# A change to a kernel

A Trainium2 kernel in raw Bass. Each change is traced through the code before it is run; then its result is given, and at the end why.

## The inputs

From the reference program:

~~~python
kernel_name = 'mk_cond_seq_d1_seqx_r2_8b4419'
_drawn_inputs = setup_inputs
def setup_inputs(seed: int=0):
    np.random.seed(seed)
    _w = jnp.asarray
    def _rec_inputs():
        import jax
        import jax.numpy as jnp
        _rk = jax.random.key(seed)
        x = -0.0003929 + 0.9999 * jax.random.normal(jax.random.fold_in(_rk, 1), (4, 1024, 512), jnp.float32)
        _lenS = 1024 - jax.random.randint(jax.random.fold_in(_rk, 7), (4,), 0, max(1, 1024 // 4) + 1, jnp.int32)
        _lenS2 = 1024 - jax.random.randint(jax.random.fold_in(_rk, 8), (4,), 0, max(1, 1024 // 4) + 1, jnp.int32)
        cond_256 = -0.0209273 + 1.04763 * jax.random.normal(jax.random.fold_in(_rk, 11), (4, 128), jnp.float32)
        return (x, cond_256)
    x, cond_256 = _rec_inputs()
    def _L0_cond_setup():
        import jax, jax.numpy as jnp
        import numpy as np
        EPS = 1e-06
        def act_quant(x):
            scale = 127.0 / jnp.clip(jnp.max(jnp.abs(x), axis=-1, keepdims=True), 1e-05, None)
            return jnp.clip(jnp.round(x * scale), -128.0, 127.0) / scale
        def weight_quant(w):
            scale = 1.0 / jnp.clip(jnp.mean(jnp.abs(w)), 1e-05, None)
            return jnp.clip(jnp.round(w * scale), -1.0, 1.0) / scale
        key = jax.random.key(seed)
        k0, k1, k2, k3, k4 = jax.random.split(key, 5)
        B, S, D, FF, C = (4, 2048, 512, 2048, 128)
        return {'x': jax.random.normal(k0, (B, S, D), jnp.float32), 'cond': jax.random.normal(k1, (B, C), jnp.float32), 'norm_w': jax.random.normal(k2, (D, C), jnp.float32) * 0.02, 'up_w': jax.random.normal(k3, (2 * FF, D), jnp.float32) * 0.02, 'down_w': jax.random.normal(k4, (D, FF), jnp.float32) * 0.02}
    _L0_cond_all = _L0_cond_setup()
    _L0_cond_in = {k: v for k, v in _L0_cond_all.items() if k in ('norm_w', 'up_w', 'down_w')}
    del _L0_cond_all
    return {'x': x, 'cond_256': cond_256, 'L0_cond_norm_w': _L0_cond_in['norm_w'], 'L0_cond_up_w': _L0_cond_in['up_w'], 'L0_cond_down_w': _L0_cond_in['down_w']}
def setup_inputs(seed=0):
    import zlib
    import numpy as np
    out = dict(_drawn_inputs(seed))
    spreads = {}
    factors = {}
    for name, (base, spread) in spreads.items():
        noise = np.random.default_rng([zlib.crc32(name.encode()), seed]).standard_normal(out[name].shape)
        drawn = base * np.exp(spread * noise) if base else spread * noise
        out[name] = jnp.asarray(drawn.astype(out[name].dtype))
    for name, factor in factors.items():
        out[name] = (out[name] * factor).astype(out[name].dtype)
    return out
~~~

## The kernel

This version passes the check below. Parts that the changes do not touch are left out, as marked.

~~~python
import math
from contextlib import ExitStack
import concourse.bass as bass
from concourse import mybir
P = 128
ALU = mybir.AluOpType
ACT = mybir.ActivationFunctionType
F32 = mybir.dt.float32
I32 = mybir.dt.int32
FP16 = mybir.dt.float16
BF16 = mybir.dt.bfloat16
AX = mybir.AxisListType
ROUND = 1.5 * 2.0 ** 23
EXPONENT = 0x7F800000
RSQRT_SEED = 0x5F3759DF
W_TOP = 2.0 ** 14
X_TOP = 2.0 ** 8
EPS = 1e-6
QMAX = 127.0
CLIP = 1e-5
OA22, OA11, OA12, OS1, OS2, OS3, OS4 = range(7)
XB11, XT1, XT2, XT3, XB21, XB22, XN4 = range(7)
NOP = 7
# ... lines 24 to 32 left out
):
    T, D = x_rows.shape
    NB, _, cols = x_cols.shape
    C, B = cond_t.shape
    J = up_t.shape[0]
    KT = D // P
    TB = T // NB
    HB = TB // 2
    TT = TB // P
    WJ = 2 * KT * P
    WO = NOP * 2 * P
    WA = 3 * 2 * P
    WS = 4 * 2 * P
    XO = NOP * 2 * HB
    PER_B = NB // B
    DC = WJ // D
    ND = J // DC
    NJ = NB * J
    LS = 4
    RS = 3
    NV = 3
    NG = 2
    assert C == P and TB == 512 and D == 512 and cols == KT * TB and J == 16 and WJ == DC * D and NB == 8
    x_rows = x_rows.rearrange("(b p i) d -> b p (i d)", p=P, i=TT)
    out = out.rearrange("(b p i) d -> b p (i d)", p=P, i=TT)
    Q_ORDER = [*range(2, J), 0, 1]
    Q_AT = {j: k for k, j in enumerate(Q_ORDER)}
    Q_FIRST = 3
    Q_COUNT = (2, 1, 1) * 4
    def h_home(b, j):
        return J + j if j < 2 and b % 2 == 1 else j
    with ExitStack() as ctx:
        def sb(name, shape, dt):
            return ctx.enter_context(nc.sbuf_tensor(name, shape, dt))
        def sem(name):
            return ctx.enter_context(nc.semaphore(name))
        lo_dram = nc.dram_tensor("w_lo_dram", [J, P, WO], FP16, kind="Internal").ap()
        w_hi = sb("w_hi", [P, J * WO], FP16)
        w_lo = sb("w_lo", [P, LS * WO], FP16)
        w_unscale = sb("w_unscale", [P, J], F32)
        dw = sb("dw", [P, J * D], BF16)
        sums = sb("sums", [P, 2 * WS], F32)
        xt = sb("xt", [P, KT, TB], F32)
        xs = sb("xs", [P, 2, D], F32)
        res = sb("res", [P, 2, D], F32)
        ta = sb("ta", [P, 2, HB], F32)
        tb = sb("tb", [P, 2, HB], F32)
        x_hi = sb("x_hi", [P, 2 * XO], FP16)
        x_lo = sb("x_lo", [P, 2 * XO], FP16)
        g = sb("g", [P, 3, TB], F32)
        p5 = sb("p5", [P, 2, HB], F32)
        h = sb("h", [P, (J + 2) * TB], F32)
        h_max = sb("h_max", [P, TB], F32)
        q = sb("q", [P, J * TB], BF16)
        raw = [q[:, k * 4 * TB:(k + 1) * 4 * TB].bitcast(F32) for k in range(RS)]
        junk = [q[:, 12 * TB + k * WJ:12 * TB + (k + 1) * WJ] for k in range(2)]
        down_raw = [sums[:, k * WJ:(k + 1) * WJ] for k in range(2)]
        xs_first = h[:, 8 * TB:12 * TB]
        zeros = h[:, 15 * TB:16 * TB].bitcast(BF16)[:, 0:TB]
        q_last = w_hi[:, 0:J * TB].bitcast(BF16)
        norm_sb = ta[:].rearrange("p a n -> p (a n)")
        res_late = [ta[:].rearrange("p a n -> p (a n)"), tb[:].rearrange("p a n -> p (a n)"),
                    *[xt[:, k, :] for k in range(KT)]]
        cond_sb = sb("cond_sb", [P, B], F32)
        cs_raw = sb("cs_raw", [P, KT * B], F32)
        cs = sb("cs", [P, KT * B], F32)
        cs_unscale = sb("cs_unscale", [P, 1], F32)
        peak = sb("peak", [P, 3], F32)
# ... lines 101 to 105 left out
        ms = sb("ms", [P, TT], F32)
        rs = sb("rs", [P, TT], F32)
        rs_t = sb("rs_t", [P, TT], F32)
        row_max = sb("row_max", [P, TT], F32)
        row_rec = sb("row_rec", [P, TT], F32)
        row_scale = sb("row_scale", [P, TT], F32)
        dequant = sb("dequant", [P, 2, TT], F32)
        d_sums = sb("d_sums", [P, ND], F32)
# ... lines 114 to 119 left out
        ps_v = ctx.enter_context(nc.psum_tensor("ps_v", [P, NV, TB], F32))
        ps_g = ctx.enter_context(nc.psum_tensor("ps_g", [P, NG, TB], F32))
        ps_y = ctx.enter_context(nc.psum_tensor("ps_y", [P, 2, TB], F32))
        ps_m = ctx.enter_context(nc.psum_tensor("ps_m", [P, TB], F32))
# ... lines 124 to 157 left out
        d_step = sem("d_step")
        d_scale_ready = sem("d_scale_ready")
        d_pass = sem("d_pass")
        dw_ready = sem("dw_ready")
        sumsq_first = sem("sumsq_first")
        sumsq_ready = sem("sumsq_ready")
        rs_step = sem("rs_step")
        rs_ready = sem("rs_ready")
        rs_rows = sem("rs_rows")
        xn_ready = sem("xn_ready")
        t_ready = sem("t_ready")
        x_hi_ready = sem("x_hi_ready")
        x_lo_ready = sem("x_lo_ready")
        pair_ready = sem("pair_ready")
        pair_copied = sem("pair_copied")
        u2_ready = sem("u2_ready")
        g_seeded = sem("g_seeded")
        u3_ready = sem("u3_ready")
        v2_ready = sem("v2_ready")
# ... lines 177 to 183 left out
        row_step = sem("row_step")
        scale_ready = sem("scale_ready")
        dequant_ready = sem("dequant_ready")
        scale_rows = sem("scale_rows")
        scaled_ready = sem("scaled_ready")
        q_ready = sem("q_ready")
        round_step = sem("round_step")
        q_act_ready = sem("q_act_ready")
        y_ready = sem("y_ready")
        y_done = sem("y_done")
        RS_STEPS = 11
        def spread_rs_at(c):
            return J // 2 + 1 if c == 1 else (c - 1) * J
        def rsqrt_at(c):
            return J // 2 if c == 1 else J if c == 2 else (c - 2) * J + 11
        def squares_at(c, i):
            return 3 + i if c == 1 else 12 + i if c == 2 else (c - 2) * J + 6 + i
        def xs_tile(c, i):
            return (c - 1) * TT + i
        def y_tile(c, i):
            return c * TT + i
        def operand(k):
            return {
                XB11: xt[:, 0:2, 0:HB],
                XT1: ta[:],
                XT2: tb[:],
                XT3: xt[:, 0:2, HB:TB],
                XB21: xt[:, 2:4, 0:HB],
                XB22: xt[:, 2:4, HB:TB],
                XN4: ta[:],
            }[k]
        block = ctx.enter_context(nc.Block())
        @block.sync
        def _(sp):
            def load_up(j):
                if j >= RS:
                    sp.wait_ge(wa_ready, j - RS + 1)
                    sp.wait_ge(s_step, 4 * (j - RS + 1))
                sp.dma_start(raw[j % RS], up_t[j]).then_inc(up_loaded[j % RS], 16)
            def store_lo(j):
                sp.wait_ge(ws_ready, j + 1)
                sp.dma_start(lo_dram[j], w_lo[:, (j % LS) * WO:(j % LS + 1) * WO]).then_inc(lo_stored[j % LS], 16)
            def load_lo(n):
                j = n % J
                sp.wait_ge(val_ready, n - LS + 1)
                sp.wait_ge(lo_stored[n % LS], 16 * (J // LS))
                sp.dma_start(w_lo[:, (n % LS) * WO:(n % LS + 1) * WO], lo_dram[j]).then_inc(lo_loaded[n % LS], 16)
            def load_xt(c):
                if c >= 1:
                    sp.wait_ge(x_lo_ready, NOP * c)
                sp.dma_start(xt[:].rearrange("p k n -> p (k n)"), x_cols[c]).then_inc(xt_loaded, 16)
            def load_xs(c, i):
                t = xs_tile(c, i)
                if t >= 2:
                    sp.wait_ge(sumsq_ready, t - 1)
                sp.dma_start(xs[:, t % 2, :], x_rows[c][:, i * D:(i + 1) * D]).then_inc(xs_loaded[t % 2], 16)
            def load_late(k):
                c, i = divmod(NB * TT - 6 + k, TT)
                sp.dma_start(res_late[k], x_rows[c][:, i * D:(i + 1) * D]).then_inc(late_loaded[k], 16)
            def store_late(k):
                u = NB * TT - 6 + k
                c, i = divmod(u, TT)
                sp.wait_ge(y_done, u + 1)
                sp.dma_start(out[c][:, i * D:(i + 1) * D], res_late[k]).then_inc(late_stored, 16)
            def load_res(c, i):
                u = y_tile(c, i)
                if u >= 2:
                    sp.wait_ge(y_stored[u % 2], 16 * (u // 2))
                sp.dma_start(res[:, u % 2, :], x_rows[c][:, i * D:(i + 1) * D]).then_inc(res_loaded[u % 2], 16)
            def store_y(c, i):
                u = y_tile(c, i)
                sp.wait_ge(y_done, u + 1)
                sp.dma_start(out[c][:, i * D:(i + 1) * D], res[:, u % 2, :]).then_inc(y_stored[u % 2], 16)
            def load_down_sum(k):
                if k < 2:
                    sp.wait_ge(ws_ready, J)
                else:
                    sp.wait_ge(d_summed, k - 1)
                sp.dma_start(down_raw[k % 2], down_t[:, k * WJ:(k + 1) * WJ]).then_inc(down_sum_loaded[k % 2], 16)
            def load_down(k):
                if k < 2:
                    sp.wait_ge(d_summed, ND - 1 + k)
                else:
                    sp.wait_ge(dw_ready, k - 1)
                sp.dma_start(down_raw[k % 2], down_t[:, k * WJ:(k + 1) * WJ]).then_inc(down_loaded[k % 2], 16)
# ... lines 269 to 277 left out
            for n in range(NJ):
# ... lines 279 to 291 left out
                if b == 1:
                    if j < 2:
                        load_down_sum(2 * j + 4)
                        load_down_sum(2 * j + 5)
                    if j == 2:
                        load_down(0)
                        load_down(1)
                    if 5 <= j < 5 + ND - 2:
                        load_down(j - 3)
                if j == 0 and 1 <= b < NB - 1:
                    load_xt(b + 1)
                for c in range(1, NB):
                    for i in range(TT):
                        if xs_tile(c, i) >= 2 and n == squares_at(c, i) - 1:
                            load_xs(c, i)
                if b >= 1 and j in (12, 13):
                    load_res(b - 1, j - 12)
                if b >= 2 and j < 4:
                    if j in (1, 2):
                        load_res(b - 2, j + 1)
                    store_y(b - 2, j)
                if b == NB - 1 and j in (4, 5, 6):
                    if j == 4:
                        sp.wait_ge(x_lo_ready, NOP * NB)
                    load_late(2 * (j - 4))
                    load_late(2 * (j - 4) + 1)
                if n + 3 >= J and n + 3 < NJ:
                    load_lo(n + 3)
            store_y(NB - 2, 0)
# ... lines 321 to 327 left out
        def _(pe):
            def product(n, op, xop, bank, half, start=False):
# ... lines 330 to 333 left out
                to = bank[:, half * HB:(half + 1) * HB]
                for kt in range(2):
                    wh = ((j * NOP + op) * 2 + kt) * P
                    wl = (((n % LS) * NOP + op) * 2 + kt) * P
                    xa = (((b % 2) * NOP + xop) * 2 + kt) * HB
                    hi, lo = x_hi[:, xa:xa + HB], x_lo[:, xa:xa + HB]
# ... lines 340 to 343 left out
            def first_pair(n):
                b, j = divmod(n, J)
                if b == 0:
                    pe.wait_ge(wa_ready, j + 1)
                else:
                    pe.wait_ge(lo_loaded[n % LS], 16 * ((n - J) // LS + 1))
                if n >= NV:
# ... lines 351 to 356 left out
            def second(n):
                pe.wait_ge(pair_copied, 2 * (n + 1))
                product(n, OS2, XT2, ps_v[:, n % NV, :], 0).then_inc(u2_ready, 1)
            def third(n):
                pe.wait_ge(g_seeded, n + 1)
                product(n, OS3, XT3, ps_v[:, n % NV, :], 0).then_inc(u3_ready, 1)
            def gates(n):
                bank = ps_g[:, n % NG, :]
                product(n, OA12, XB21, bank, 0)
                product(n, OS4, XB22, bank, 1).then_inc(gate_ready, 1)
            def fourth(n):
                pe.wait_ge(v2_ready, n + 1)
                product(n, OA22, XN4, ps_v[:, n % NV, :], 0).then_inc(val_ready, 1)
            def turn(k, column):
                return pe.transpose(ps_y[:, 1, k * P:(k + 1) * P], column.to_broadcast([P, P]), ident[:])
            def turn_peak(j):
                pe.wait_ge(w_clamped, j + 1)
                if j >= 1:
                    pe.wait_ge(w_step, 2 * j - 1)
                turn(j % 2, peak[:, j % 2:j % 2 + 1]).then_inc(w_rows, 1)
            def spread_rs(c):
                pe.wait_ge(rs_ready, c + 1)
                if c >= 1:
                    pe.wait_ge(xn_ready, c * KT)
                if c >= 3:
                    pe.wait_ge(scaled_ready, (c - 2) * J)
                for i in range(TT):
                    last = pe.transpose(ps_m[:, i * P:(i + 1) * P], rs[:, i:i + 1].to_broadcast([P, P]), ident[:])
                last.then_inc(rs_rows, 1)
            def turn_max(b):
                pe.wait_ge(h_max_ready, (b + 1) * J)
                pe.wait_ge(xn_ready, min(b + 3, NB) * KT)
                pe.wait_ge(scaled_ready, b * J)
                for i in range(TT):
                    last = pe.transpose(ps_m[:, i * P:(i + 1) * P], h_max[:, i * P:(i + 1) * P], ident[:])
                last.then_inc(max_rows, 1)
            def spread_scale(b):
                pe.wait_ge(scale_ready, b + 1)
                for i in range(TT):
                    last = pe.transpose(ps_m[:, i * P:(i + 1) * P], row_scale[:, i:i + 1].to_broadcast([P, P]), ident[:])
                last.then_inc(scale_rows, 1)
            def down(b, i):
                if i == 0:
                    pe.wait_ge(q_ready, (b + 1) * J)
                    if b == 0:
                        pe.wait_ge(dw_ready, ND)
                if y_tile(b, i) >= 2:
                    pe.wait_ge(y_done, y_tile(b, i) - 1)
                for j in range(J):
                    last = pe.matmul(ps_y[:, i % 2, :], q[:, j * TB + i * P:j * TB + (i + 1) * P],
                                     dw[:, j * D:(j + 1) * D], start=(j == 0), stop=(j == J - 1))
                last.then_inc(y_ready, 1)
            pe.wait_ge(consts_loaded, 32)
            for kt in range(KT):
                last = pe.matmul(ps_y[:, 0, kt * B:(kt + 1) * B], norm_sb[:, kt * P:(kt + 1) * P], cond_sb[:],
                                 start=True, stop=True)
            last.then_inc(cs_matmul, 1)
            pe.wait_ge(zeros_ready, 1)
            for k in range(NG):
                pe.matmul(ps_g[:, k, :], zeros[:, 0:P], zeros, start=True, stop=True)
            pe.wait_ge(ident_ready, 2)
            pe.wait_ge(cs_peak, 1)
            turn(2, peak[:, 2:3]).then_inc(cs_rows, 1)
            pe.wait_ge(cs_step, 2)
            turn_peak(0)
            spread_rs(0)
            turn_peak(1)
            for n in range(NJ + 1):
                b, j = divmod(n, J)
                if n < NJ:
                    first_pair(n)
                if n >= 1:
                    third(n - 1)
                    gates(n - 1)
                if b == 0 and j + 2 < J:
                    turn_peak(j + 2)
                if n < NJ:
                    second(n)
                if n >= 1:
                    fourth(n - 1)
                if n == NJ:
                    break
                if n == J + 4:
                    pe.wait_ge(d_sum_ready, 1)
                    turn(3, d_sum[:]).then_inc(d_rows, 1)
                if 1 <= b and j == 2:
                    spread_scale(b - 1)
                for c in range(1, NB):
                    if n == spread_rs_at(c):
                        spread_rs(c)
                if b >= 2 and j < 3:
                    down(b - 2, j + 1)
                if b >= 1 and j == J - 1:
                    down(b - 1, 0)
                if 1 <= b and j == 1:
                    turn_max(b - 1)
            down(NB - 2, 1)
            turn_max(NB - 1)
            down(NB - 2, 2)
            spread_scale(NB - 1)
            down(NB - 2, 3)
            banks = [ps_v[:, 0, :], ps_v[:, 1, :], ps_v[:, 2, :], ps_g[:, 0, :]]
            def last_down(j, i):
                return pe.matmul(banks[i], q_last[:, j * TB + i * P:j * TB + (i + 1) * P],
                                 dw[:, j * D:(j + 1) * D], start=(j == 0), stop=(j == J - 1))
            def quantized(j):
                if j % 2 == 0:
                    pe.wait_ge(q_ready, (NB - 1) * J + j // 2 + 1)
                else:
                    pe.wait_ge(q_act_ready, (j + 1) // 2)
            for j in range(J - 4):
# ... lines 468 to 477 left out
        def _(act):
            def copies(n):
                act.wait_ge(pair_ready, n + 1)
                if n >= NG:
                    act.wait_ge(g_ready, n - NG + 1)
                act.copy(ps_g[:, n % NG, 0:HB], ps_v[:, n % NV, 0:HB]).then_inc(pair_copied, 1)
                if n >= 2:
                    act.wait_ge(v2_ready, n - 1)
                act.copy(p5[:, n % 2, :], ps_v[:, n % NV, HB:TB]).then_inc(pair_copied, 1)
            def gelu(n):
                act.wait_ge(gate_ready, n + 1)
                if n < J:
                    act.wait_ge(w_unscaled, n + 1)
                if n >= 3:
                    act.wait_ge(h_max_ready, n - 2)
                act.activation(g[:, n % 3, :], ps_g[:, n % NG, :], ACT.Gelu,
                               scale=w_unscale[:, n % J:n % J + 1]).then_inc(g_ready, 1)
            def absolute(n):
                b, j = divmod(n, J)
                at = h_home(b, j) * TB
                act.wait_ge(h_ready, n + 1)
                act.activation(g[:, n % 3, :], h[:, at:at + TB], ACT.Abs).then_inc(h_abs_ready, 1)
            def square(c, i):
                if i == 0 and c >= 1:
                    act.wait_ge(rs_ready, c)
                if c == 0:
                    act.wait_ge(xs_first_loaded, 16)
                    tile, done = xs_first[:, i * D:(i + 1) * D], sumsq_first
                else:
                    t = xs_tile(c, i)
                    act.wait_ge(xs_loaded[t % 2], 16 * (t // 2 + 1))
                    tile, done = xs[:, t % 2, :], sumsq_ready
                act.activation(tile, tile, ACT.Square, accum_out=sumsq[:, i:i + 1]).then_inc(done, 1)
            def high(c, k):
                if k < 1:
                    act.wait_ge(xn_ready, c * KT + 2)
                elif k in (XB21, XB22):
                    act.wait_ge(xn_ready, c * KT + 4)
                else:
                    act.wait_ge(t_ready, c * 4 + {XT1: 1, XT2: 2, XT3: 3, XN4: 4}[k])
                if c >= 2:
                    act.wait_ge(val_ready, (c - 1) * J)
                at = ((c % 2) * NOP + k) * 2 * HB
                act.copy(x_hi[:, at:at + 2 * HB].rearrange("p (a n) -> p a n", a=2), operand(k)).then_inc(x_hi_ready, 1)
            def weight_bound(j):
                act.wait_ge(up_loaded[j % RS], (j // RS + 1) * 16)
                if j >= 2:
                    act.wait_ge(w_rows, j - 1)
                act.activation(junk[j % 2], raw[j % RS], ACT.Abs,
                               accum_out=peak[:, j % 2:j % 2 + 1]).then_inc(w_peak, 1)
            def weight_high(j):
                act.wait_ge(w_scaled, j + 1)
                act.activation(w_hi[:, j * WO:j * WO + WA], raw[j % RS][:, 2 * P:WJ], ACT.Copy,
                               scale=w_scale[:, j % 2:j % 2 + 1]).then_inc(wa_hi_ready, 1)
            def sum_down(k):
                act.wait_ge(down_sum_loaded[k % 2], (k // 2 + 1) * 16)
                if k >= 2:
                    act.wait_ge(d_summed, k - 1)
                act.activation(junk[k % 2], down_raw[k % 2], ACT.Abs,
                               accum_out=d_sums[:, k:k + 1]).then_inc(d_summed, 1)
# ... lines 538 to 592 left out
            for j in range(1, J, 2):
                at = h_home(NB - 1, j) * TB
                act.wait_ge(scaled_ready, (NB - 1) * J + j + 1)
                act.activation(h[:, at:at + TB], h[:, at:at + TB], ACT.Copy, bias=ROUND).then_inc(round_step, 1)
                act.wait_ge(round_step, (j + 1) // 2)
                act.activation(q_last[:, j * TB:(j + 1) * TB], h[:, at:at + TB], ACT.Copy,
                               bias=-ROUND).then_inc(q_act_ready, 1)
        @block.gpsimd
        def _(pool):
# ... lines 602 to 620 left out
            def weight_clamp(j):
                pool.wait_ge(w_peak, j + 1)
                at = peak[:, j % 2:j % 2 + 1]
                pool.tensor_scalar(at, at, 2.0 ** -100, 2.0 ** 110, ALU.max, ALU.min).then_inc(w_clamped, 1)
            def weight_unscale(j):
                pool.wait_ge(w_scaled, j + 1)
                if j == 0:
                    pool.wait_ge(cs_step, 5)
                pool.tensor_scalar(w_unscale[:, j:j + 1], p2[:, j % 2:j % 2 + 1], cs_unscale[:], None,
                                   ALU.mult).then_inc(w_unscaled, 1)
            def sums_high(j):
                pool.wait_ge(w_scaled, j + 1)
                pool.wait_ge(s_step, 4 * (j + 1))
                pool.tensor_scalar(w_hi[:, j * WO + WA:(j + 1) * WO], sums[:, (j % 2) * WS:(j % 2 + 1) * WS],
                                   w_scale[:, j % 2:j % 2 + 1], None, ALU.mult).then_inc(ws_hi_ready, 1)
            for j in range(J):
                sum_pair(j, 0)
# ... lines 638 to 642 left out
            for k in range(ND):
                part = down_raw[k % 2]
                pool.wait_ge(down_loaded[k % 2], (k // 2 + 1) * 16)
                pool.tensor_scalar(part, part, d_scale[:], ROUND, ALU.mult, ALU.add).then_inc(d_pass, 1)
                pool.wait_ge(d_pass, 2 * k + 1)
                pool.tensor_scalar(part, part, -ROUND, 1.0, ALU.add, ALU.mult).then_inc(d_pass, 1)
                pool.wait_ge(d_pass, 2 * k + 2)
                pool.tensor_scalar(dw[:, k * WJ:(k + 1) * WJ], part, 1.0, -1.0, ALU.min, ALU.max).then_inc(dw_ready, 1)
        @block.vector
        def _(dve):
            def power_of_two(slot, step, count, top, scale):
                a, p = peak_all[:, slot:slot + 1], p2[:, slot:slot + 1]
                dve.wait_ge(step, count)
                dve.tensor_scalar(p.bitcast(I32), a.bitcast(I32), EXPONENT, None, ALU.bitwise_and).then_inc(step, 1)
                dve.wait_ge(step, count + 1)
                return dve.tensor_scalar(scale.bitcast(I32), p.bitcast(I32), -1.0,
                                         float((254 << 23) + int(math.log2(top)) * (1 << 23)), ALU.mult, ALU.add)
            def weight_scale(j):
                slot = j % 2
                dve.wait_ge(w_rows, j + 1)
                dve.tensor_reduce(peak_all[:, slot:slot + 1], ps_y[:, 1, slot * P:(slot + 1) * P], AX.X,
                                  ALU.max).then_inc(w_step, 1)
                if j >= 2:
                    dve.wait_ge(w_unscaled, j - 1)
                    dve.wait_ge(wa_hi_ready, j - 1)
                    dve.wait_ge(ws_hi_ready, j - 1)
                power_of_two(slot, w_step, 2 * j + 1, W_TOP, w_scale[:, slot:slot + 1]).then_inc(w_scaled, 1)
            def weight_low_a(j):
                dve.wait_ge(w_scaled, j + 1)
                dve.wait_ge(wa_hi_ready, j + 1)
                if j >= LS:
                    dve.wait_ge(val_ready, j - LS + 1)
                    dve.wait_ge(lo_stored[j % LS], 16 * (j // LS))
                at = (j % LS) * WO
                dve.scalar_tensor_tensor(out=w_lo[:, at:at + WA], in0=raw[j % RS][:, 2 * P:WJ],
                                         scalar=w_scale[:, j % 2:j % 2 + 1], in1=w_hi[:, j * WO:j * WO + WA],
                                         op0=ALU.mult, op1=ALU.subtract).then_inc(wa_ready, 1)
            def weight_low_s(j):
                dve.wait_ge(ws_hi_ready, j + 1)
                at = (j % LS) * WO + WA
                dve.scalar_tensor_tensor(out=w_lo[:, at:at + WS], in0=sums[:, (j % 2) * WS:(j % 2 + 1) * WS],
                                         scalar=w_scale[:, j % 2:j % 2 + 1], in1=w_hi[:, j * WO + WA:(j + 1) * WO],
                                         op0=ALU.mult, op1=ALU.subtract).then_inc(ws_ready, 1)
            def rsqrt(c):
                base = c * RS_STEPS
                if c == 0:
                    dve.wait_ge(sumsq_first, TT)
                else:
                    dve.wait_ge(sumsq_ready, c * TT)
                if c >= 1:
                    dve.wait_ge(rs_rows, c)
                dve.tensor_scalar(ms[:], sumsq[:], 1.0 / D, EPS, ALU.mult, ALU.add).then_inc(rs_step, 1)
                dve.wait_ge(rs_step, base + 1)
                dve.tensor_scalar(rs_t[:].bitcast(I32), ms[:].bitcast(I32), 1, None,
                                  ALU.logical_shift_right).then_inc(rs_step, 1)
                dve.wait_ge(rs_step, base + 2)
                dve.tensor_scalar(rs[:].bitcast(I32), rs_t[:].bitcast(I32), -1.0, float(RSQRT_SEED),
                                  ALU.mult, ALU.add).then_inc(rs_step, 1)
                dve.wait_ge(rs_step, base + 3)
                for k in range(3):
                    dve.tensor_tensor(rs_t[:], rs[:], rs[:], ALU.mult).then_inc(rs_step, 1)
                    dve.wait_ge(rs_step, base + 3 * k + 4)
                    dve.scalar_tensor_tensor(out=rs_t[:], in0=rs_t[:], scalar=-0.5, in1=ms[:],
                                             op0=ALU.mult, op1=ALU.mult).then_inc(rs_step, 1)
                    dve.wait_ge(rs_step, base + 3 * k + 5)
                    last = dve.scalar_tensor_tensor(out=rs[:], in0=rs_t[:], scalar=1.5, in1=rs[:],
                                                    op0=ALU.add, op1=ALU.mult)
                    if k < 2:
                        last.then_inc(rs_step, 1)
                        dve.wait_ge(rs_step, base + 3 * k + 6)
                    else:
                        last.then_inc(rs_ready, 1)
            def norm(c, kt):
                dve.wait_ge(rs_rows, c + 1)
                dve.wait_ge(xt_loaded, (c + 1) * 16)
                at = kt * B + c // PER_B
                dve.scalar_tensor_tensor(out=xt[:, kt, :], in0=xt[:, kt, :], scalar=cs[:, at:at + 1], in1=ps_m[:],
                                         op0=ALU.mult, op1=ALU.mult).then_inc(xn_ready, 1)
            def difference(c, k):
                if k == XT1:
                    dve.wait_ge(xn_ready, c * KT + 2)
                    dve.tensor_tensor(ta[:], xt[:, 0:2, HB:TB], xt[:, 0:2, 0:HB], ALU.subtract).then_inc(t_ready, 1)
                elif k == XT2:
                    dve.wait_ge(xn_ready, c * KT + 4)
                    dve.wait_ge(t_ready, c * 4 + 1)
                    dve.tensor_tensor(tb[:], xt[:, 2:4, HB:TB], ta[:], ALU.subtract).then_inc(t_ready, 1)
                elif k == XT3:
                    dve.wait_ge(t_ready, c * 4 + 1)
                    dve.tensor_tensor(xt[:, 0:2, HB:TB], xt[:, 2:4, HB:TB], xt[:, 0:2, HB:TB],
                                      ALU.subtract).then_inc(t_ready, 1)
                else:
                    dve.wait_ge(t_ready, c * 4 + 2)
                    dve.wait_ge(x_lo_ready, c * NOP + XT1 + 1)
                    dve.tensor_tensor(ta[:], xt[:, 2:4, 0:HB], tb[:], ALU.subtract).then_inc(t_ready, 1)
            def low(c, k):
                at = ((c % 2) * NOP + k) * 2 * HB
                dve.wait_ge(x_hi_ready, c * NOP + k + 1)
                dve.tensor_tensor(x_lo[:, at:at + 2 * HB].rearrange("p (a n) -> p a n", a=2), operand(k),
                                  x_hi[:, at:at + 2 * HB].rearrange("p (a n) -> p a n", a=2),
                                  ALU.subtract).then_inc(x_lo_ready, 1)
            def seed_gate(n):
                dve.wait_ge(u2_ready, n + 1)
                dve.tensor_tensor(ps_g[:, n % NG, HB:TB], ps_v[:, n % NV, 0:HB], p5[:, n % 2, :],
                                  ALU.add).then_inc(g_seeded, 1)
            def second_val(n):
                dve.wait_ge(u3_ready, n + 1)
                dve.tensor_tensor(ps_v[:, n % NV, HB:TB], ps_v[:, n % NV, 0:HB], p5[:, n % 2, :],
                                  ALU.add).then_inc(v2_ready, 1)
            def hidden(n):
                b, j = divmod(n, J)
                at = h_home(b, j) * TB
                dve.wait_ge(val_ready, n + 1)
                dve.wait_ge(g_ready, n + 1)
                if b >= 1 and j >= 2:
                    dve.wait_ge(q_ready, (b - 1) * J + Q_AT[j] + 1)
                if b >= 2 and j < 2:
                    dve.wait_ge(q_ready, (b - 2) * J + Q_AT[j] + 1)
                dve.scalar_tensor_tensor(out=h[:, at:at + TB], in0=ps_v[:, n % NV, :],
                                         scalar=w_unscale[:, j:j + 1], in1=g[:, n % 3, :],
                                         op0=ALU.mult, op1=ALU.mult).then_inc(h_ready, 1)
            def peak_of(n):
                b, j = divmod(n, J)
                dve.wait_ge(h_abs_ready, n + 1)
                if j == 0:
                    if b >= 1:
                        dve.wait_ge(max_rows, b)
                    dve.tensor_copy(h_max[:], g[:, n % 3, :]).then_inc(h_max_ready, 1)
                else:
                    dve.wait_ge(h_max_ready, n)
                    dve.tensor_tensor(h_max[:], g[:, n % 3, :], h_max[:], ALU.max).then_inc(h_max_ready, 1)
            def row_scales(b):
                dve.wait_ge(max_rows, b + 1)
                dve.tensor_reduce(row_max[:], ps_m[:].rearrange("p (i n) -> p i n", i=TT), AX.X,
                                  ALU.max).then_inc(row_step, 1)
                dve.wait_ge(row_step, 3 * b + 1)
                dve.tensor_scalar(row_max[:], row_max[:], CLIP, None, ALU.max).then_inc(row_step, 1)
                dve.wait_ge(row_step, 3 * b + 2)
                dve.reciprocal(row_rec[:], row_max[:]).then_inc(row_step, 1)
                dve.wait_ge(row_step, 3 * b + 3)
                dve.tensor_scalar(row_scale[:], row_rec[:], QMAX, None, ALU.mult).then_inc(scale_ready, 1)
            def row_dequant(b):
                if b == 0:
                    dve.wait_ge(d_step, 5)
                dve.tensor_scalar(dequant[:, b % 2, :], row_max[:], 1.0 / QMAX, d_mean[:], ALU.mult,
                                  ALU.mult).then_inc(dequant_ready, 1)
            def scaled(b, j):
                at = h_home(b, j) * TB
                dve.wait_ge(scale_rows, b + 1)
                dve.tensor_tensor(h[:, at:at + TB], h[:, at:at + TB], ps_m[:], ALU.mult).then_inc(scaled_ready, 1)
            def rounded(b, j, to):
                at = h_home(b, j) * TB
                dve.wait_ge(scaled_ready, b * J + (Q_AT[j] if b < NB - 1 else j) + 1)
                if 1 <= b < NB - 1:
                    dve.wait_ge(y_ready, b * TT)
                dve.tensor_scalar(to[:, j * TB:(j + 1) * TB], h[:, at:at + TB], ROUND, ROUND, ALU.add,
                                  ALU.subtract).then_inc(q_ready, 1)
            def residual(b, i, bank):
                u = y_tile(b, i)
# ... lines 801 to 803 left out
                if late >= 0:
                    dve.wait_ge(late_loaded[late], 16)
                    tile = res_late[late]
                else:
                    dve.wait_ge(res_loaded[u % 2], 16 * (u // 2 + 1))
                    tile = res[:, u % 2, :]
                dve.scalar_tensor_tensor(out=tile, in0=bank, scalar=dequant[:, b % 2, i:i + 1],
                                         in1=tile, op0=ALU.mult, op1=ALU.add).then_inc(y_done, 1)
            dve.wait_ge(cs_matmul, 1)
            dve.tensor_scalar(cs_raw[:], ps_y[:, 0, 0:KT * B], 1.0, None, ALU.add).then_inc(cs_step, 1)
            dve.wait_ge(cs_step, 1)
            dve.tensor_reduce(peak[:, 2:3], cs_raw[:], AX.X, ALU.max, apply_absolute_value=True).then_inc(cs_peak, 1)
# ... lines 816 to 818 left out
            dve.tensor_scalar(peak_all[:, 2:3], peak_all[:, 2:3], 2.0 ** -100, 2.0 ** 110, ALU.max,
                              ALU.min).then_inc(cs_step, 1)
            power_of_two(2, cs_step, 3, X_TOP, cs_scale[:]).then_inc(cs_scaled, 1)
            dve.tensor_scalar(cs_unscale[:], p2[:, 2:3], 1.0 / (W_TOP * X_TOP), None, ALU.mult).then_inc(cs_step, 1)
            dve.wait_ge(cs_scaled, 1)
            dve.tensor_scalar(cs[:], cs_raw[:], cs_scale[:], None, ALU.mult).then_inc(cs_scaled, 1)
            for i in range(2, TT):
                tile = xs_first[:, i * D:(i + 1) * D]
# ... lines 827 to 851 left out
            for n in range(NJ + 2):
                b, j = divmod(n, J)
                if 1 <= b < NB and j == 2:
                    row_scales(b - 1)
                if n >= 2:
                    hidden(n - 2)
                if 1 <= n < NJ + 1:
                    second_val(n - 1)
                if n >= 2:
                    peak_of(n - 2)
                if b >= 2 and j < 4 and n < NJ:
                    residual(b - 2, j, ps_y[:, j % 2, :])
                k = j - Q_FIRST
                tiles = []
                if 1 <= b < NB and 0 <= k < len(Q_COUNT):
                    tiles = Q_ORDER[sum(Q_COUNT[:k]):sum(Q_COUNT[:k + 1])]
                for t in tiles:
                    scaled(b - 1, t)
                if b == 0 and j + 2 < J:
                    weight_scale(j + 2)
                if n < NJ:
                    seed_gate(n)
                if n == 0:
                    low(0, XN4)
                for t in tiles:
                    rounded(b - 1, t, q)
                if b == 0:
                    if j + 2 < J:
                        weight_low_a(j + 2)
                        weight_low_s(j + 2)
# ... lines 882 to 898 left out
                    if j == 15:
                        low(1, XB21)
                        low(1, XB22)
                        low(1, XN4)
                if b == 1 and j == 3:
                    dve.wait_ge(d_summed, ND)
                    dve.tensor_reduce(d_sum[:], d_sums[:], AX.X, ALU.add).then_inc(d_sum_ready, 1)
                if b == 1 and j == 4:
# ... lines 907 to 914 left out
                    dve.scalar_tensor_tensor(out=d_total[:], in0=d_one[:], scalar=float(P), in1=d_total[:],
                                             op0=ALU.mult, op1=ALU.add).then_inc(d_step, 1)
                    dve.wait_ge(d_step, 4)
                    dve.tensor_scalar(d_mean[:], d_total[:], 1.0 / (J * P * D), CLIP, ALU.mult,
# ... lines 919 to 955 left out
def kernel(x, cond_256, L0_cond_norm_w, L0_cond_up_w, L0_cond_down_w):
# ... lines 957 to 963 left out
    FF = down.shape[1]
    TB, KT, J = 512, D // 128, FF // 128
# ... lines 966 to 976 left out
    for name, a in laid.items():
        a = _np.ascontiguousarray(a)
        arrays[f"in_{name}_dram"] = a
        args.append(nc.dram_tensor(f"in_{name}_dram", a.shape, _mybir.dt.from_np(a.dtype), kind="ExternalInput").ap())
    args.append(nc.dram_tensor("out_0_dram", rows.shape, _mybir.dt.float32, kind="ExternalOutput").ap())
# ... lines 982 to 985 left out
~~~

## The check

Each version is built for the chip and then run in the instruction-level simulator with its race detector on. The run must end, and the outputs must be finite and agree with the reference within bounds. A version can fail by a data race, a semaphore race, a deadlock, NaN or inf, wrong values, a read of memory that it has not written, or a refusal by the build. The simulator fills memory that was never written with NaN and refuses most reads of bytes that still belong to an earlier tile.

## Change 1, to the kernel above

~~~diff
--- before.py
+++ after.py
@@ -57,8 +57,8 @@
     out = out.rearrange("(b p i) d -> b p (i d)", p=P, i=TT)
     Q_ORDER = [*range(2, J), 0, 1]
     Q_AT = {j: k for k, j in enumerate(Q_ORDER)}
-    Q_FIRST = 3
-    Q_COUNT = (2, 1, 1) * 4
+    Q_FIRST = 4
+    Q_COUNT = (2, 1) * 5 + (1,)
     def h_home(b, j):
         return J + j if j < 2 and b % 2 == 1 else j
     with ExitStack() as ctx:
@@ -67,6 +67,8 @@
         def sem(name):
             return ctx.enter_context(nc.semaphore(name))
         lo_dram = nc.dram_tensor("w_lo_dram", [J, P, WO], FP16, kind="Internal").ap()
+        rs_dram = nc.dram_tensor("rs_dram", [NB, T // NB], F32, kind="Internal").ap()
+        scale_dram = nc.dram_tensor("scale_dram", [NB, T // NB], F32, kind="Internal").ap()
         w_hi = sb("w_hi", [P, J * WO], FP16)
         w_lo = sb("w_lo", [P, LS * WO], FP16)
         w_unscale = sb("w_unscale", [P, J], F32)
@@ -79,6 +81,7 @@
         tb = sb("tb", [P, 2, HB], F32)
         x_hi = sb("x_hi", [P, 2 * XO], FP16)
         x_lo = sb("x_lo", [P, 2 * XO], FP16)
+        by_row = sb("by_row", [P, TB], F32)
         g = sb("g", [P, 3, TB], F32)
         p5 = sb("p5", [P, 2, HB], F32)
         h = sb("h", [P, (J + 2) * TB], F32)
@@ -164,6 +167,10 @@
         rs_step = sem("rs_step")
         rs_ready = sem("rs_ready")
         rs_rows = sem("rs_rows")
+        rs_stored = sem("rs_stored")
+        rs_loaded = sem("rs_loaded")
+        scale_stored = sem("scale_stored")
+        scale_loaded = sem("scale_loaded")
         xn_ready = sem("xn_ready")
         t_ready = sem("t_ready")
         x_hi_ready = sem("x_hi_ready")
@@ -192,12 +199,10 @@
         y_ready = sem("y_ready")
         y_done = sem("y_done")
         RS_STEPS = 11
-        def spread_rs_at(c):
-            return J // 2 + 1 if c == 1 else (c - 1) * J
         def rsqrt_at(c):
-            return J // 2 if c == 1 else J if c == 2 else (c - 2) * J + 11
+            return J // 2 - 1 if c == 1 else 12 if c == 2 else (c - 2) * J + 11
         def squares_at(c, i):
-            return 3 + i if c == 1 else 12 + i if c == 2 else (c - 2) * J + 6 + i
+            return 3 + i if c == 1 else 8 + i if c == 2 else (c - 2) * J + 6 + i
         def xs_tile(c, i):
             return (c - 1) * TT + i
         def y_tile(c, i):
@@ -245,6 +250,23 @@
                 c, i = divmod(u, TT)
                 sp.wait_ge(y_done, u + 1)
                 sp.dma_start(out[c][:, i * D:(i + 1) * D], res_late[k]).then_inc(late_stored, 16)
+            def spread_rs(c):
+                sp.wait_ge(rs_ready, c + 1)
+                sp.dma_start(rs_dram[c].rearrange("(p i) -> p i", p=P), rs[:]).then_inc(rs_stored, 16)
+            def load_rs(c):
+                sp.wait_ge(rs_stored, 16 * c)
+                sp.wait_ge(xn_ready, c * KT)
+                if c >= 3:
+                    sp.wait_ge(scaled_ready, (c - 2) * J)
+                sp.dma_start(by_row[:], rs_dram[c:c + 1].to_broadcast([P, TB])).then_inc(rs_loaded, 16)
+            def spread_scale(b):
+                sp.wait_ge(scale_ready, b + 1)
+                sp.dma_start(scale_dram[b].rearrange("(p i) -> p i", p=P), row_scale[:]).then_inc(scale_stored, 16)
+                sp.wait_ge(scale_stored, 16 * (b + 1))
+                sp.wait_ge(xn_ready, min(b + 3, NB) * KT)
+                if b >= 1:
+                    sp.wait_ge(scaled_ready, b * J)
+                sp.dma_start(by_row[:], scale_dram[b:b + 1].to_broadcast([P, TB])).then_inc(scale_loaded, 16)
             def load_res(c, i):
                 u = y_tile(c, i)
                 if u >= 2:
@@ -298,8 +320,15 @@
                         load_down(1)
                     if 5 <= j < 5 + ND - 2:
                         load_down(j - 3)
+                if b >= 1 and j == 2:
+                    spread_scale(b - 1)
                 if j == 0 and 1 <= b < NB - 1:
                     load_xt(b + 1)
+                for c in range(1, NB):
+                    if n == rsqrt_at(c):
+                        spread_rs(c)
+                    if n == (rsqrt_at(c) if c < 3 else (c - 1) * J - 1):
+                        load_rs(c)
                 for c in range(1, NB):
                     for i in range(TT):
                         if xs_tile(c, i) >= 2 and n == squares_at(c, i) - 1:
@@ -374,24 +403,22 @@
                 if j >= 1:
                     pe.wait_ge(w_step, 2 * j - 1)
                 turn(j % 2, peak[:, j % 2:j % 2 + 1]).then_inc(w_rows, 1)
-            def spread_rs(c):
-                pe.wait_ge(rs_ready, c + 1)
-                if c >= 1:
-                    pe.wait_ge(xn_ready, c * KT)
-                if c >= 3:
-                    pe.wait_ge(scaled_ready, (c - 2) * J)
+            def spread_rs_first():
+                pe.wait_ge(rs_ready, 1)
                 for i in range(TT):
                     last = pe.transpose(ps_m[:, i * P:(i + 1) * P], rs[:, i:i + 1].to_broadcast([P, P]), ident[:])
                 last.then_inc(rs_rows, 1)
             def turn_max(b):
                 pe.wait_ge(h_max_ready, (b + 1) * J)
-                pe.wait_ge(xn_ready, min(b + 3, NB) * KT)
-                pe.wait_ge(scaled_ready, b * J)
+                if b == 0:
+                    pe.wait_ge(xn_ready, KT)
+                else:
+                    pe.wait_ge(scale_ready, b)
                 for i in range(TT):
                     last = pe.transpose(ps_m[:, i * P:(i + 1) * P], h_max[:, i * P:(i + 1) * P], ident[:])
                 last.then_inc(max_rows, 1)
-            def spread_scale(b):
-                pe.wait_ge(scale_ready, b + 1)
+            def spread_scale_last():
+                pe.wait_ge(scale_ready, NB)
                 for i in range(TT):
                     last = pe.transpose(ps_m[:, i * P:(i + 1) * P], row_scale[:, i:i + 1].to_broadcast([P, P]), ident[:])
                 last.then_inc(scale_rows, 1)
@@ -419,7 +446,7 @@
             turn(2, peak[:, 2:3]).then_inc(cs_rows, 1)
             pe.wait_ge(cs_step, 2)
             turn_peak(0)
-            spread_rs(0)
+            spread_rs_first()
             turn_peak(1)
             for n in range(NJ + 1):
                 b, j = divmod(n, J)
@@ -439,11 +466,6 @@
                 if n == J + 4:
                     pe.wait_ge(d_sum_ready, 1)
                     turn(3, d_sum[:]).then_inc(d_rows, 1)
-                if 1 <= b and j == 2:
-                    spread_scale(b - 1)
-                for c in range(1, NB):
-                    if n == spread_rs_at(c):
-                        spread_rs(c)
                 if b >= 2 and j < 3:
                     down(b - 2, j + 1)
                 if b >= 1 and j == J - 1:
@@ -453,7 +475,7 @@
             down(NB - 2, 1)
             turn_max(NB - 1)
             down(NB - 2, 2)
-            spread_scale(NB - 1)
+            spread_scale_last()
             down(NB - 2, 3)
             banks = [ps_v[:, 0, :], ps_v[:, 1, :], ps_v[:, 2, :], ps_g[:, 0, :]]
             def last_down(j, i):
@@ -689,8 +711,10 @@
                     dve.wait_ge(sumsq_first, TT)
                 else:
                     dve.wait_ge(sumsq_ready, c * TT)
-                if c >= 1:
-                    dve.wait_ge(rs_rows, c)
+                if c == 1:
+                    dve.wait_ge(rs_rows, 1)
+                elif c >= 2:
+                    dve.wait_ge(rs_stored, 16 * (c - 1))
                 dve.tensor_scalar(ms[:], sumsq[:], 1.0 / D, EPS, ALU.mult, ALU.add).then_inc(rs_step, 1)
                 dve.wait_ge(rs_step, base + 1)
                 dve.tensor_scalar(rs_t[:].bitcast(I32), ms[:].bitcast(I32), 1, None,
@@ -713,11 +737,18 @@
                     else:
                         last.then_inc(rs_ready, 1)
             def norm(c, kt):
-                dve.wait_ge(rs_rows, c + 1)
                 dve.wait_ge(xt_loaded, (c + 1) * 16)
                 at = kt * B + c // PER_B
-                dve.scalar_tensor_tensor(out=xt[:, kt, :], in0=xt[:, kt, :], scalar=cs[:, at:at + 1], in1=ps_m[:],
-                                         op0=ALU.mult, op1=ALU.mult).then_inc(xn_ready, 1)
+                if c == 0:
+                    dve.wait_ge(rs_rows, 1)
+                    dve.scalar_tensor_tensor(out=xt[:, kt, :], in0=xt[:, kt, :], scalar=cs[:, at:at + 1], in1=ps_m[:],
+                                             op0=ALU.mult, op1=ALU.mult).then_inc(xn_ready, 1)
+                else:
+                    dve.wait_ge(rs_loaded, c * 16)
+                    tile = xt[:, kt, :].rearrange("q (i p) -> q i p", i=TT)
+                    dve.scalar_tensor_tensor(out=tile, in0=tile, scalar=cs[:, at:at + 1],
+                                             in1=by_row[:].rearrange("q (p i) -> q i p", i=TT),
+                                             op0=ALU.mult, op1=ALU.mult).then_inc(xn_ready, 1)
             def difference(c, k):
                 if k == XT1:
                     dve.wait_ge(xn_ready, c * KT + 2)
@@ -779,6 +810,8 @@
                 dve.wait_ge(row_step, 3 * b + 2)
                 dve.reciprocal(row_rec[:], row_max[:]).then_inc(row_step, 1)
                 dve.wait_ge(row_step, 3 * b + 3)
+                if b >= 1:
+                    dve.wait_ge(scale_stored, 16 * b)
                 dve.tensor_scalar(row_scale[:], row_rec[:], QMAX, None, ALU.mult).then_inc(scale_ready, 1)
             def row_dequant(b):
                 if b == 0:
@@ -787,8 +820,14 @@
                                   ALU.mult).then_inc(dequant_ready, 1)
             def scaled(b, j):
                 at = h_home(b, j) * TB
-                dve.wait_ge(scale_rows, b + 1)
-                dve.tensor_tensor(h[:, at:at + TB], h[:, at:at + TB], ps_m[:], ALU.mult).then_inc(scaled_ready, 1)
+                if b == NB - 1:
+                    dve.wait_ge(scale_rows, 1)
+                    dve.tensor_tensor(h[:, at:at + TB], h[:, at:at + TB], ps_m[:], ALU.mult).then_inc(scaled_ready, 1)
+                else:
+                    dve.wait_ge(scale_loaded, 16 * (b + 1))
+                    tile = h[:, at:at + TB].rearrange("q (i p) -> q i p", i=TT)
+                    dve.tensor_tensor(tile, tile, by_row[:].rearrange("q (p i) -> q i p", i=TT),
+                                      ALU.mult).then_inc(scaled_ready, 1)
             def rounded(b, j, to):
                 at = h_home(b, j) * TB
                 dve.wait_ge(scaled_ready, b * J + (Q_AT[j] if b < NB - 1 else j) + 1)
~~~

### Trace

1. Hunks in the diff's order.
 - `Q_FIRST` goes from 3 to 4, and `Q_COUNT` from `(2, 1, 1) * 4` to `(2, 1) * 5 + (1,)`. These set when the vector queue scales and rounds tiles of `h` into `q`.
 - New DRAM tensors `rs_dram` and `scale_dram`, [8, 512] F32.
 - New SBUF tensor `by_row`, [128, 512] F32, 2048 bytes per partition.
 - New semaphores `rs_stored`, `rs_loaded`, `scale_stored`, `scale_loaded`.
 - `spread_rs_at` goes. `rsqrt_at` becomes 7 and 12 for c = 1 and 2, and `squares_at(2, i)` becomes 8 + i.
 - The sync queue gains `spread_rs`, `load_rs`, `spread_scale` and their calls.
 - The tensor queue keeps only the first rs spread and the last scale spread. `turn_max` gets new waits on `ps_m`.
 - `rsqrt`, `norm`, `row_scales` and `scaled` read or wait on the new route. The bodies of `hidden`, `rounded` and the main vector loop are unchanged.

2. Space. The large tensors in bytes per partition: `w_hi` 57344, `w_lo` 14336, `dw` 16384, `sums` 8192, `xt` 8192, `xs` and `res` 8192, `ta` and `tb` 4096, `x_hi` and `x_lo` 28672, `g` 6144, `p5` 2048, `h` 36864, `h_max` 2048, `q` 16384. With `w_unscale` at 64 they give 208960, and 211008 with `by_row`. The Trainium skill's SBUF page leaves about 208 KiB usable, about 212,800 bytes. The remaining bytes, about 1,800, must hold some two dozen small tensors and the identity. Several of those declarations are left out, so the sum cannot be finished. At 32 bytes for each small tensor and 512 for the identity it fits.

3. Layout of the new rows. `rs_dram[c].rearrange("(p i) -> p i", p=P)` puts `rs[p, i]` at 4p + i. `by_row[:].rearrange("q (p i) -> q i p", i=TT)` then reads position 4p + i at (i, p), and `xt[:, kt, :].rearrange("q (i p) -> q i p", i=TT)` pairs it with column 128i + p. The old transpose put `rs[:, i]` in `ps_m[:, i*P:(i+1)*P]`, which is also column 128i + p. The values agree, and `scaled` uses the same mapping.

4. Can a DRAM read overtake its store? `load_rs(c)` has `sp.wait_ge(rs_stored, 16 * c)`, and stores 1 to c give exactly 16c. `spread_scale(b)` waits `scale_stored` at 16(b+1) before its load. The DMA page asks for the full completion count between dependent DMAs, and both waits use it.

5. Is `by_row` overwritten while in use? First trip: `load_rs(1)` waits `xn_ready` 4, `load_rs(2)` waits 8, and scale 0 waits 12, so norms 1 and 2 are finished. Middle: `load_rs(3)` waits `scaled_ready` 16, and scale 1 waits `xn_ready` 16. Last: `load_rs(7)` waits `scaled_ready` 80, scale 5 waits `xn_ready` 32, and scale 6 also waits `scaled_ready` 96. Each reload follows the last reader.

6. Sources rewritten? `rsqrt(c)` for c >= 2 waits `rs_stored` 16(c-1). The last op of `row_scales(b)` waits `scale_stored` 16b. At b = 7 that is 112, which scales 0 to 6 supply. Both `rs` and `row_scale` are held until stored.

7. `ps_m` after the removed waits. `turn_max(0)` waits `xn_ready` 4, so norm 0, the only norm still reading `ps_m`, is done. `turn_max(b)` waits `scale_ready` b, after the reduce of b-1 through the `row_step` chain. `spread_scale_last` waits `scale_ready` 8. The bank is ordered.

8. Sync queue at n = 7: `spread_rs(1)` waits `rs_ready` 2, from `rsqrt(1)`, whose four squares come at 3 to 6. At n = 18 `spread_scale(0)` waits `scale_ready` 1, from `row_scales(0)`, the first vector work of n = 18, then norm 2. The places of `rsqrt` and `norm` in the vector loop are left out. No cycle shows in the printed lines here.

9. Now the first hunk, with real numbers. `Q_ORDER` is 2, 3, ..., 15, 0, 1. The new counts are 2,1,2,1,2,1,2,1,2,1,1, which total 16, so every tile is visited. With `k = j - Q_FIRST` the tiles fall as: j=4: 2,3; j=5: 4; j=6: 5,6; j=7: 7; j=8: 8,9; j=9: 10; j=10: 11,12; j=11: 13; j=12: 14,15; j=13: 0; j=14: 1. Does each round precede the overwrite of its `h` tile?

10. The overwriting side is `hidden(n - 2)`, called near the top of iteration n, ahead of `scaled` and `rounded`. Take n = 20, so b = 1 and j = 4. The call is `hidden(18)`, with `divmod(18, 16)` = (1, 2). Inside, `if b >= 1 and j >= 2:` holds, and the wait is `dve.wait_ge(q_ready, (b - 1) * J + Q_AT[j] + 1)` = 0 + 0 + 1 = 1.

11. Who raises `q_ready` to 1? `rounded(0, 2, q)` carries `.then_inc(q_ready, 1)`. At n = 19, j = 3 and k = -1, so `tiles` is empty. The tiles 2 and 3 are first taken at n = 20, where `rounded(b - 1, t, q)` comes after `seed_gate(n)`, later on the same vector queue than the wait of step 10.

12. Could another printed increment meet that wait? `rounded` is the only printed producer of `q_ready`. `down(0, 0)` waits `(b + 1) * J` = 16 for block 0, which is one increment per tile of that block, so an extra early increment would break that count. Rounding on the scalar queue increments `q_act_ready`, not `q_ready`. The vector queue is in order, so it cannot pass the wait to reach `rounded`.

13. The old numbers for comparison: with `Q_FIRST = 3`, tiles 2 and 3 were rounded at n = 19, so `q_ready` was 2 when `hidden(18)` came at n = 20. The shift by one iteration removed that margin. For a later tile: tile 4 is rounded at j = 5 in the new order and overwritten by `hidden` at j = 6, which would be in time. Tile 3 is rounded at j = 4 and overwritten at j = 5, also in time. Only tile 2 is one iteration late, and it is met first.

14. Consequence: the vector queue stops at `hidden(18)`. The tensor queue then lacks `g_seeded` for product 20 and `v2_ready` for 19, and the scalar and sync queues stop behind them. Nothing external can raise `q_ready`.

15. Weighing: the new DRAM route and `by_row` reuse are ordered, and the space is close but appears to fit. The self-wait at n = 20 is certain on every schedule, independent of DMA timing, and precedes any output. The forecast is a hang of the vector queue waiting for `q_ready` 1.

Verdict before the run: it deadlocks (chance of passing: 3 in 100).

### Result

The version deadlocked.

~~~text
DeadlockException: Deadlock detected!
simulate(): machine quiescent with 22 timeline(s) still parked — deadlock:
  Core 0: DVE waits for an instruction of its own.
  Core 0: DVE is stuck at I-10169 (TensorScalarPtr, kernel.py:791): q_ready (Sem187) is 0 and must b
~~~

## Trying a fix

Steps 9 to 12 found it: DVE holds `q_ready` at 0 (the message is cut after that) because `hidden(18)` precedes `rounded(0, 2, q)` at n = 20. Tile 2 must be rounded at j = 3; moving it alone leaves the later schedule as changed, without another `h` slot.

~~~diff
--- before.py
+++ after.py
@@ -58,6 +58,6 @@
     Q_ORDER = [*range(2, J), 0, 1]
     Q_AT = {j: k for k, j in enumerate(Q_ORDER)}
-    Q_FIRST = 4
-    Q_COUNT = (2, 1) * 5 + (1,)
+    Q_FIRST = 3
+    Q_COUNT = (1, 1) + (1, 2) * 4 + (1, 1)
     def h_home(b, j):
         return J + j if j < 2 and b % 2 == 1 else j
~~~

The counts total 16 over j = 3 to 14. Tile 2 is rounded at j = 3, tile 3 at j = 4, and every later tile keeps the changed place, so each rounding precedes its overwrite. The new risk is that `scaled(0, 2)` needs `scale_loaded` at n = 19, while the sync queue first passes `load_down(1)`, which needs `d_summed` 8 from partly left-out scalar work. That work likely needs no late step of n = 19. A pass is likely. Chance of passing: 84 in 100.

The patched version passed the check.

The run confirms the new tile order in the simulator; no chip ran it. The patch cures the fault. It gives up tile 2's later place: DVE now needs `scale_loaded` at j = 3, with one iteration less for the DMA. "must be rounded at j = 3" is too strong: at j = 4 it could precede `hidden(n - 2)`. The forecast's "likely" rested on left-out scalar lines; the run shows no stall there.

## Why change 1 failed

The rule comes from the code and the message: one queue runs in order, so a wait cannot be met by an instruction behind it. Before the change `Q_COUNT = (2, 1, 1) * 4` from j = 3 kept each rounding at least one iteration ahead of its `hidden`.

A chip would likely hang too (not run): the wait is in the program, and the Trainium skill's page on hangs lists unsatisfiable semaphore waits as a cause.

The trace in hindsight. The forecast was right. Steps 9 to 12 decided it, and they hold.

Step 2 rested on left-out declarations and a guessed 32 bytes per small tensor. The result settles that doubt, since the version was built and simulated. Step 8 left the places of `rsqrt` and `norm` open; the patched version keeps the DRAM route and passes, which settles that for the simulator.

To carry over. When a change delays when tiles are consumed in a software pipeline, recompute for each tile the iteration of the consuming step against the iteration whose wait needs it, and, within one in-order queue, which of the two is issued first.
